# A change to a kernel

A Trainium2 kernel in raw Bass. Each change is traced through the code before it is run; then its result is given, and at the end why.

## The inputs

The reference program's inputs, by name, type and shape:

~~~text
x: float32 [8, 128, 256]
ctx_2048: float32 [8, 128, 256]
mask_BxS2_bk0: bool [8, 128]
g_xattn: float32 [4]
g_ffn: float32 [4]
L0_xattn_time_decay: float32 [256]
L0_xattn_time_first: float32 [256]
L0_ffn_Wr: float32 [8, 256]
L0_ffn_Wg: float32 [8, 176, 256]
L0_ffn_Wu: float32 [8, 176, 256]
L0_ffn_Wd: float32 [8, 256, 176]
L0_ffn_Wsg: float32 [352, 256]
L0_ffn_Wsu: float32 [352, 256]
L0_ffn_Wsd: float32 [256, 352]
L1_ffn_norm_w: float32 [256]
L1_ffn_gate_w: float32 [32, 256]
L1_ffn_w13: float32 [32, 256, 256]
L1_ffn_w2: float32 [32, 128, 256]
L1_ffn_shared_gate_w: float32 [256, 128]
L1_ffn_shared_up_w: float32 [256, 128]
L1_ffn_shared_down_w: float32 [128, 256]
L2_xattn_Wq: float32 [256, 256]
L2_xattn_Wk: float32 [256, 256]
L2_xattn_Wv: float32 [256, 256]
L2_ffn_Wg: float32 [8, 256, 256]
L2_ffn_Wu: float32 [8, 256, 256]
L2_ffn_Wd: float32 [8, 256, 256]
L2_ffn_Ga: float32 [2, 256, 64]
L2_ffn_Gb: float32 [2, 64, 256]
L2_ffn_Ua: float32 [2, 256, 64]
L2_ffn_Ub: float32 [2, 64, 256]
L2_ffn_Da: float32 [2, 256, 64]
L2_ffn_Db: float32 [2, 64, 256]
L2_ffn_Wr: float32 [256, 8]
L2_ffn_temperature: float32 [1]
L3_xattn_wq: float32 [256, 256]
L3_xattn_bq: float32 [256]
L3_xattn_wkv: float32 [512, 256]
L3_xattn_bkv: float32 [512]
L3_xattn_wp: float32 [256, 256]
L3_xattn_bp: float32 [256]
L3_ffn_router_w: float32 [8, 256]
L3_ffn_gate_w: float32 [8, 512, 256]
L3_ffn_up_w: float32 [8, 512, 256]
L3_ffn_down_w: float32 [8, 256, 512]
~~~

## The kernel

This version passes the check below. Parts that the changes do not touch are left out, as marked.

~~~python
from contextlib import ExitStack
import numpy as np
import concourse.bass as bass
from concourse import mybir
from concourse.alu_op_type import AluOpType as ALU
STAGES = 8
F32 = mybir.dt.float32
F16 = mybir.dt.float16
BF16 = mybir.dt.bfloat16
U8 = mybir.dt.uint8
ACT = mybir.ActivationFunctionType
AX = mybir.AxisListType
P = 128
B, S, D = 8, 128, 256
T = B * S
KD = D // P
HALF = T // 2
# ... lines 18 to 22 left out
E1, F1 = 32, 128
# ... lines 24 to 29 left out
NT = (NT0, NT1, NT2, NT3)
EXPERTS = (E0, E1, E2, E3)
ROUTER_AT = (0, E0, E0 + E1, E0 + E1 + E2)
# ... lines 33 to 38 stand in the diff
GOLDEN_LOWER = float(0.5 - np.log(4.0 / 3.0))
# ... lines 40 to 43 left out
ROUND = 1.5 * 2.0 ** 23
def build(nc, a, out):
    with ExitStack() as ctx:
        def sb(name, shape, dt=F32):
            return ctx.enter_context(nc.sbuf_tensor(name, shape, dt))
        sems = {}
        def sem(name, k=None):
            key = name if k is None else f"{name}_{k}"
            if key not in sems:
                sems[key] = ctx.enter_context(nc.semaphore(key))
            return sems[key]
        ps = ctx.enter_context(nc.psum_tensor("ps", [P, 8, 512], F32))
        x = sb("x", [P, B, D])
# ... lines 57 to 62 stand in the diff
        ident = sb("ident", [P, P])
        ident16 = sb("ident16", [P, P], F16)
# ... lines 65 to 71 stand in the diff
        veps = sb("veps", [P, B])
        rstd = sb("rstd", [P, B])
        rms = sb("rms", [P, B])
# ... lines 75 to 80 stand in the diff
        wdec = sb("wdec", [P, KD])
        tinv = sb("tinv", [P, 1])
        mask8 = sb("mask8", [P, B, S], U8)
        k2T = sb("k2T", [P, B, H2 // 4, S], F16)
# ... lines 85 to 105 left out
            def take(self, shape, dt=F32, rows=P):
                n = 1
                for k in shape:
                    n *= k
                words = n if dt == F32 else (n + 1) // 2
                v = arena[0:rows, self.at:self.at + words]
                self.at += words
                assert self.at <= ARENA, self.at
                if dt != F32:
                    v = v.bitcast(dt)
                if len(shape) > 1:
                    names = "abcdef"[:len(shape)]
                    v = v.rearrange(f"p ({' '.join(names)}) -> p {' '.join(names)}",
                                    **{c: k for c, k in zip(names[1:], shape[1:])})
                return v
# ... lines 121 to 123 left out
        ar = Arena()
        LW = B * SEG
# ... lines 126 to 128 left out
        wk_bb = ar.take([LW + 1])
# ... lines 130 to 136 stand in the diff
        wq_f = wb[:, 0, :].rearrange("p (w o d) -> p w o d", w=2, o=KD)
        wq_i = wb[:, 1, 0:HALF].bitcast(BF16).rearrange("p (w o d) -> p w o d", w=2, o=KD)
        wq_diag = wb[:, 1, HALF:T].rearrange("p (k o) -> p k o", k=4)
        ar = Arena()
        a1_mask = ar.take([B, S])
        a1_neg = ar.take([B, S])
        a1_p = ar.take([B, S])
        a1_pT = ar.take([B, S])
        a1_s = ar.take([6, B])
# ... lines 146 to 152 stand in the diff
        f_wT = ar.take([T], rows=E1)
# ... lines 154 to 162 left out
        m_sel = ar.take([B, E1])
        m_last = ar.take([B, E1])
        m_raw = ar.take([T], rows=E1)
        m_selT = ar.take([T], rows=E1)
        m_cum = ar.take([T], rows=E1)
# ... lines 168 to 176 stand in the diff
        ar = Arena()
        a2_q = ar.take([B, H2, DH2])
        a2_st = ar.take([B, H2, 4, DH2], F16)
        a2_qT = ar.take([2, H2 // 4, S], F16)
# ... lines 181 to 184 left out
        ar = Arena()
# ... lines 186 to 197 left out
        def bank(k):
            return ps[:, k, :]
# ... lines 200 to 205 stand in the diff
            return 2 * tiles(L)
        def slot_tiles(L, slot):
            return sum((NT[m] + 1 - slot) // 2 for m in range(L))
        def wb_loads(L, slot):
            return slot_tiles(L, slot) + (slot_tiles(1, slot) if L else 0)
        def at(n, j, per=2):
            return n if j is None else per * j + n
        def turns_before(s):
            return s if s < 7 else 6
        @block.sync
        def _(sp):
# ... lines 217 to 221 left out
            sp.dma_start(normw[:, :], a["norm_w"]).then_inc(sem("small_in"), 16)
# ... lines 223 to 227 left out
            for k in range(LORA_T):
                if k:
                    sp.wait_ge(sem("folded_out"), 16 * k)
                if k % (F2 // P) == 0:
                    if k:
                        sp.wait_ge(sem("fold_mm"), k)
                    sp.dma_start(lora[:, :, :], a["lora"][:, k * P // F2]).then_inc(sem("lora_in"), 16)
# ... lines 235 to 238 left out
            sp.dma_start(wr[:, :, :], a["wr"]).then_inc(sem("late_in"), 16)
            sp.dma_start(wq2[:, :, :], a["wq2"]).then_inc(sem("late_in"), 16)
            sp.dma_start(bq3[:, :], a["bq3"].partition_broadcast(P)).then_inc(sem("late_in"), 16)
            sp.dma_start(bp3[:, :], a["bp3"].partition_broadcast(P)).then_inc(sem("late_in"), 16)
            sp.dma_start(mask8[:, :, :].rearrange("p b s -> p (b s)"),
                         a["mask"].rearrange("b s -> (b s)").partition_broadcast(P)).then_inc(sem("late_in"), 16)
            sp.wait_ge(sem("ones"), 1)
            for L in range(2):
                sp.dma_start(routed[L][EXPERTS[L]].rearrange("(p k) -> p k", p=P), ones[:, 0:T // P]).then_inc(sem("ones_out"), 16)
            sp.wait_ge(sem("ones_out"), 16 * 2)
# ... lines 249 to 257 stand in the diff
                    sp.wait_ge(sem("wT_ready", 1), 1)
                else:
                    sp.wait_ge(sem("wT_half"), (2, None, 4, 6)[L])
# ... lines 261 to 267 stand in the diff
                sp.dma_start(wb[:, slot, :], routed[L][row].partition_broadcast(P))\
# ... lines 269 to 280 stand in the diff
                    if i >= 2:
                        w_load(a["w0"][i], i % 2, i - 1)
                        sp.wait_ge(sem("sw_done"), 2 * i - 2)
                    for lo, hi, row in PIECES[i]:
# ... lines 285 to 299 left out
            def loads_3():
                per = F3 // P
# ... lines 302 to 314 left out
            sp.wait_ge(sem("late_in"), 16 * 5)
        @block.gpsimd
        def _(pool):
            steps = [0]
            def link(ins):
                steps[0] += 1
                ins.then_inc(sem("pool_step"), 1)
                pool.wait_ge(sem("pool_step"), steps[0])
# ... lines 323 to 358 left out
            def whole_weights():
# ... lines 360 to 367 left out
                for k in range(4):
                    ins = nc.gpsimd.tensor_scalar(wq_diag[:, k, :], ident[:, :], wq_s[:, 1, k:k + 1], None, ALU.mult)
                ins.then_inc(sem("wq_diag"), 1)
            def keys_2():
                for b in range(B):
# ... lines 373 to 388 left out
                    ins = nc.gpsimd.tensor_tensor(k_st[:, sl, :, 3, :], raw, k_st[:, sl, :, 2, :], ALU.subtract)
                    ins.then_inc(sem("k2_split"), 1)
                    pool.wait_ge(sem("k2_split"), b + 1)
            def sw(L, k, half, j=None):
                loads = 32 if L == 0 else 16
                arrived = 16 * wb_loads(L, k % 2) + loads * (k // 2 + 1)
                n = halves(L) + 2 * k + half + 1
                pool.wait_ge(sem("silu_done"), at(n, j, 4))
# ... lines 397 to 403 stand in the diff
                for k in range(2):
                    for half in range(2):
                        sw(L, k, half)
                with pool.Fori(0, TURNS[L]) as j:
# ... lines 408 to 421 left out
            if STAGES > 2:
                pool.wait_ge(sem("late_in"), 16 * 5)
# ... lines 424 to 449 left out
        def _(act):
            act.wait_ge(sem("small_in"), 16 * 5)
            nc.scalar.activation(tg[:, :], gates[:, :], ACT.Tanh).then_inc(sem("tg"), 1)
            nc.scalar.activation(wdec[:, :], td[:, :], ACT.Exp).then_inc(sem("decay"), 1)
            def turned(s, dst, scale=None):
                for half in range(2):
                    act.wait_ge(sem("turn"), 2 * turns_before(s) + half + 1)
                    for c in range(KD):
                        src = bank(2 * c + half)
                        o = dst(c, half)
                        if len(o.shape) == 3:
# ... lines 461 to 466 stand in the diff
                return lambda c, half: t[:, c, half * (B // 2):(half + 1) * (B // 2), 1:SEG]
            act.wait_ge(sem("wkv_edges"), 5)
            for half in range(2):
                act.wait_ge(sem("ctxT_turn"), half + 1)
                for c in range(KD):
                    nc.scalar.activation(seg_of(ctxT)(c, half), bank(4 + 2 * c + half).rearrange("p (b s) -> p b s", b=B // 2),
                                         ACT.Copy).then_inc(sem("ctxT_ready"), 1)
# ... lines 474 to 479 left out
            for k in range(LORA_T):
# ... lines 481 to 483 left out
                nc.scalar.activation(fold_add[:, 0:2 * D], bank(4), ACT.Copy).then_inc(sem("fold_add"), 1)
                nc.scalar.activation(fold_add[:, 2 * D:3 * D], ps[:, 5, 0:D], ACT.Copy).then_inc(sem("fold_add"), 1)
# ... lines 486 to 491 left out
            for b in range(B):
# ... lines 493 to 496 left out
                nc.scalar.activation(k_raw[:, sl, :], ps[:, 6, 0:D], ACT.Copy).then_inc(sem("k2_raw"), 1)
# ... lines 498 to 508 left out
                nc.scalar.activation(k3T[:, b, :, :].rearrange("p g s -> p (g s)"), bank(4), ACT.Copy).then_inc(sem("k3_ready"), 1)
# ... lines 510 to 516 left out
            nc.scalar.activation(wscale[:, :, :].rearrange("p a b -> p (a b)"), bank(5), ACT.Copy).then_inc(sem("wi"), 1)
# ... lines 518 to 521 left out
            def wT_copy(L):
                n = EXPERTS[L]
                act.wait_ge(sem("w_turn"), L + 1)
                dst = m_raw if L == 1 else f_wT
                for h in range(2):
                    nc.scalar.activation(dst[0:n, h * HALF:(h + 1) * HALF], ps[0:n, 5 + h, :], ACT.Copy)\
                        .then_inc(sem("wT_out" if L == 1 else "wT_half"), 1)
            def silu(L, k, half, j=None):
                n = halves(L) + 2 * k + half + 1
# ... lines 531 to 576 stand in the diff
                turned(2, xT_of)
# ... lines 578 to 580 left out
                for h in range(2):
# ... lines 582 to 588 stand in the diff
                nc.scalar.activation(m_r, ps[0:E1, 0, 0:D], ACT.Copy).then_inc(sem("r_out"), 1)
            if STAGES > 4:
                turned(4, xT_of)
# ... lines 592 to 595 left out
                for b in range(B):
                    act.wait_ge(sem("q2_norm"), b + 1)
                    nc.scalar.activation(a2_st[:, b, :, 1, :], a2_q[:, b, :, :], ACT.Copy).then_inc(sem("q2_hi_act"), 1)
                for n in range(4 * B):
# ... lines 600 to 603 left out
                    nc.scalar.activation(a2_p[:, n % 2, :, :, :].rearrange("p j g s -> p (j g s)"),
# ... lines 605 to 611 stand in the diff
                                     scale=tinv[:, 0:1]).then_inc(sem("golden_tanh"), 1)
                act.wait_ge(sem("golden_dist"), 1)
                nc.scalar.activation(f_w[:, :, 0:E2], f_a, ACT.Exp, scale=-1.0 / 0.1).then_inc(sem("golden_exp"), 1)
                nc.scalar.activation(f_b, f_a, ACT.Exp, scale=-1.0 / 0.3).then_inc(sem("golden_exp"), 1)
                ffn(2)
            if STAGES > 6:
# ... lines 618 to 628 left out
                for b in range(B):
# ... lines 630 to 634 left out
                    for h in range(2):
# ... lines 636 to 638 left out
                        nc.scalar.activation(a3_pT[:, 8 * h:8 * h + 8, :].rearrange("p h s -> p (h s)"),
# ... lines 640 to 646 stand in the diff
        def _(pe):
            def turn(s, src=xn):
                for t in range(B):
                    pe.wait_ge(sem("xn_ready"), B * s + t + 1)
                    for c in range(KD):
                        last = nc.tensor.transpose(ps[:, 2 * c + t // 4, (t % 4) * S:(t % 4 + 1) * S],
# ... lines 653 to 667 stand in the diff
                pe.wait_ge(sem("w_ready"), L + 1)
                for t in range(B):
                    last = nc.tensor.transpose(ps[0:n, 5 + t // 4, (t % 4) * S:(t % 4 + 1) * S],
                                               f_w[:, t, 0:n], ident[:, :])
                if L == 1:
                    for t in range(B):
                        last = nc.tensor.transpose(ps[0:n, (7, 4)[t // 4], (t % 4) * S:(t % 4 + 1) * S],
                                                   m_sel[:, t, :], ident[:, :])
# ... lines 676 to 717 stand in the diff
                gate_up(L, 0, 1)
                turn_w(L)
                if L == 1:
# ... lines 721 to 723 left out
                    last.then_inc(sem("last_turn"), 1)
                    pe.wait_ge(sem("last_out"), 1)
# ... lines 726 to 729 left out
                    last.then_inc(sem("xs_mm"), 1)
# ... lines 731 to 740 left out
                with pe.Fori(0, TURNS[L]) as j:
                    pair(2, j)
                    pair(3, j)
                if NT[L] % 2:
# ... lines 745 to 751 stand in the diff
                    pe.wait_ge(sem("r_out"), 1)
                    for t in range(B):
                        nc.tensor.matmul(ps[:, 4 + t // 2, (t % 2) * D:(t % 2 + 1) * D], m_dropT[:, t * S:(t + 1) * S], m_r,
                                         start=False, stop=False, skip_group_check=True)
# ... lines 756 to 789 left out
            for b in range(B):
# ... lines 791 to 800 left out
                nc.tensor.matmul(bank(5), ones[0:1, :], bkv3[:, :], start=False, stop=True).then_inc(sem("kv3_mm"), 1)
# ... lines 802 to 824 left out
            for c in range(KD):
                pe.wait_ge(sem("wkv_y"), c + 1)
                if c == 0:
                    pe.wait_ge(sem("turned"), 2 * KD)
# ... lines 829 to 833 left out
            pe.wait_ge(sem("k2_ready"), B)
# ... lines 835 to 840 stand in the diff
                turn(2)
                pe.wait_ge(sem("turned"), 2 * KD * 3)
# ... lines 843 to 860 left out
            if STAGES > 4:
                turn(4)
                pe.wait_ge(sem("turned"), 2 * KD * 5)
# ... lines 864 to 979 left out
        def _(dve):
            steps = [0]
            def link(ins):
                steps[0] += 1
                ins.then_inc(sem("dve_step"), 1)
                dve.wait_ge(sem("dve_step"), steps[0])
            def layer_norm(s, signal=True):
# ... lines 987 to 989 left out
                for t in range(B):
                    ins = nc.vector.bn_aggr(mv[:, t, :], stats[:, t, :])
# ... lines 992 to 994 left out
                for t in range(B):
                    ins = nc.vector.tensor_scalar(xn[:, t, :], x[:, t, :], mv[:, t, 0:1], rstd[:, t:t + 1],
                                                  ALU.subtract, ALU.mult)
                    if signal:
                        ins.then_inc(sem("xn_ready"), 1)
# ... lines 1000 to 1003 left out
            def wkv():
# ... lines 1005 to 1007 left out
                for c in range(KD):
                    dve.wait_ge(sem("turned"), 2 * KD)
                    k = wk_k[:, c, :, :].rearrange("p b s -> p (b s)")
                    pp = wk_pp[:, 1:LW + 1]
                    before = wk_pp[:, 0:LW]
# ... lines 1013 to 1020 left out
                for c in range(KD):
# ... lines 1022 to 1030 left out
                    link(nc.vector.reciprocal(wk_d[:, 0, :], wk_d[:, 0, :]))
                    ins = nc.vector.tensor_tensor(wk_k[:, c, :, :].rearrange("p b s -> p (b s)"), wk_d[:, 0, :], wk_d[:, 1, :], ALU.mult)
# ... lines 1033 to 1041 stand in the diff
                link(ins)
# ... lines 1043 to 1052 left out
            def softmax(L):
# ... lines 1054 to 1059 left out
                nc.vector.tensor_tensor(lg, scores, spread(mx, n), ALU.subtract).then_inc(sem("router_arg"), 1)
# ... lines 1061 to 1064 left out
            def before(v):
# ... lines 1066 to 1071 left out
            def make_tri():
                link(nc.vector.memset(f_tri, 0.0))
                for e in range(1, E0):
                    ins = nc.vector.memset(f_tri[:, e, 0:e], 1.0)
                link(ins)
            def hidden(L, k, half, j=None):
# ... lines 1078 to 1087 stand in the diff
                if before:
                    e = k - 1 if j is None else 2 * j + (k - 1)
# ... lines 1090 to 1127 stand in the diff
                link(nc.vector.tensor_reduce(f_rk, f_cmp, AX.X, ALU.add))
# ... lines 1129 to 1131 left out
            if STAGES > 2:
# ... lines 1133 to 1141 left out
                nc.vector.tensor_tensor(a1_p, a1_p, spread(a1_s[:, 1, :], S), ALU.subtract).then_inc(sem("a1_arg"), 1)
# ... lines 1143 to 1147 left out
                for b in range(B):
                    ins = nc.vector.scalar_tensor_tensor(x[:, b, :], ps[:, b // 2, (b % 2) * D:(b % 2 + 1) * D],
                                                         a1_s[:, 4, b:b + 1], x[:, b, :], ALU.mult, ALU.add)
                link(ins)
            if STAGES > 3:
# ... lines 1153 to 1157 left out
                link(nc.vector.scalar_tensor_tensor(flat, xn[:, :, :].rearrange("p t d -> p (t d)"), tg[:, 5:6], flat, ALU.mult, ALU.add))
                dve.wait_ge(sem("rms"), 1)
# ... lines 1160 to 1165 stand in the diff
                nc.vector.tensor_copy(m_x[:, :, 0:E1], f_w)
                for t in range(B):
                    ins = nc.vector.max(m_top[:, t, :], f_w[:, t, :])
                link(ins)
                link(nc.vector.memset(m_top[:, :, TOP1:8], -1.0))
                for t in range(B):
                    ins = nc.vector.match_replace(m_rep[:, t, :], m_top[:, t, :], m_x[:, t, :], -2.0)
# ... lines 1173 to 1177 left out
                nc.vector.tensor_tensor(f_w, f_w, spread(f_s8[:, 4, :], E1), ALU.mult).then_inc(sem("w_ready"), 1)
                dve.wait_ge(sem("wT_out"), 4)
                link(nc.vector.tensor_tensor_scan(m_cum, m_selT, m_zero, 0.0, ALU.add, ALU.add))
                nc.vector.scalar_tensor_tensor(f_wT, m_cum, float(CAPACITY), m_raw, ALU.is_le, ALU.mult)\
                    .then_inc(sem("wT_ready", 1), 1)
                nc.vector.scalar_tensor_tensor(m_dropT, m_cum, float(CAPACITY), m_raw, ALU.is_gt, ALU.mult)\
# ... lines 1184 to 1189 stand in the diff
                groups = a2_q.rearrange("p b h d -> p (b h) d")
# ... lines 1191 to 1209 left out
                for b in range(B):
# ... lines 1211 to 1215 left out
                    ins = nc.vector.tensor_tensor(a2_o, pv[:, :, 0:DH2], a2_rc.unsqueeze(2).to_broadcast((P, H2, DH2)), ALU.mult)
                    ins.then_inc(sem("o2"), 1)
                    dve.wait_ge(sem("o2"), b + 1)
# ... lines 1219 to 1225 stand in the diff
                dve.wait_ge(sem("golden_tanh"), 1)
# ... lines 1227 to 1252 left out
            if STAGES > 6:
                def whole(src, k):
                    amax, scale, inv = (a3_s[:, k, i, :] for i in range(3))
# ... lines 1256 to 1258 left out
                    for t in range(B):
                        ins = nc.vector.tensor_scalar(a3_y[:, t, :], src[:, t, :], inv[:, t:t + 1], ROUND, ALU.mult, ALU.add)
# ... lines 1261 to 1264 left out
                def whole_out(k):
                    dve.wait_ge(sem("whole_mm", k), 1)
                    for t in range(B):
                        ins = nc.vector.scalar_tensor_tensor(a3_y[:, t, :], ps[:, t // 2, (t % 2) * D:(t % 2 + 1) * D],
# ... lines 1269 to 1281 left out
                for b in range(B):
# ... lines 1283 to 1291 left out
                    def out_3(b):
# ... lines 1293 to 1295 left out
                        for i in range(4):
                            ins = nc.vector.tensor_tensor(a3_o[:, b, :].rearrange("p (g i d) -> p i g d", i=4, d=DH3)[:, i, :, :],
                                                          pv[:, 4 * i:4 * i + 4, 0:DH3],
                                                          a3_rc[:, 4 * i:4 * i + 4].unsqueeze(2).to_broadcast((P, 4, DH3)), ALU.mult)
                        ins.then_inc(sem("o3"), 1)
# ... lines 1301 to 1307 left out
                flat = x[:, :, :].rearrange("p t d -> p (t d)")
# ... lines 1309 to 1314 stand in the diff
                link(nc.vector.tensor_tensor(f_eq, f_cmp, f_w[:, :, 0:E3].unsqueeze(2).to_broadcast((P, B, E3, E3)), ALU.mult))
# ... lines 1316 to 1325 left out
def pack_tiles(gate, up, down):
# ... lines 1327 to 1330 left out
    first = [pad(m).reshape(n, P, KD, P).transpose(0, 3, 2, 1).reshape(n, P, D) for m in (gate, up)]
# ... lines 1332 to 1359 left out
    both = np.concatenate([i["L2_xattn_Wk"], i["L2_xattn_Wv"]])
# ... lines 1361 to 1380 left out
~~~

## The check

Each version is built for the chip and then run in the instruction-level simulator with its race detector on. The run must end, and the outputs must be finite and agree with the reference within bounds. A version can fail by a data race, a semaphore race, a deadlock, NaN or inf, wrong values, a read of memory that it has not written, or a refusal by the build. The simulator fills memory that was never written with NaN and refuses most reads of bytes that still belong to an earlier tile.

## Change 1, to the kernel above

~~~diff
--- before.py
+++ after.py
@@ -33,6 +33,7 @@
 ROUTERS = E0 + E1 + E2 + E3
 TOP0, TOP1 = 2, 4
 CAPACITY = 2 * T * TOP1 // E1
+WSCALE = 64.0
 WROW = 3 * D
 LORA_E, LORA_R = 2, 64
 GOLDEN_CENTER = float(1.0 / np.e)
@@ -57,6 +58,7 @@
         xn = sb("xn", [P, B, D])
         turned_buf = sb("turned_buf", [P, KD * B * SEG])
         xT = turned_buf[:, 0:KD * T].rearrange("p (c t) -> p c t", c=KD)
+        x16 = turned_buf[:, 0:KD * T].bitcast(F16).rearrange("p (i c t) -> p i c t", i=2, c=KD)
         wk_k = turned_buf[:, :].rearrange("p (c b s) -> p c b s", c=KD, b=B)
         ctx_sb = sb("ctx_sb", [P, B, D])
         ctxT = sb("ctxT", [P, KD, B, SEG])
@@ -65,7 +67,9 @@
         identb = sb("identb", [P, P], BF16)
         gates = sb("gates", [P, 8])
         tg = sb("tg", [P, 8])
+        tg_ffn = sb("tg_ffn", [P, 8])
         wr = sb("wr", [P, KD, ROUTERS])
+        wr16 = sb("wr16", [P, 2, KD, ROUTERS], F16)
         normw = sb("normw", [P, KD])
         stats = sb("stats", [P, B, 6])
         mv = sb("mv", [P, B, 2])
@@ -75,6 +79,7 @@
         mhalf = sb("mhalf", [P, 256])
         ones = sb("ones", [P, P])
         W = sb("W", [P, 2, WROW])
+        W16 = sb("W16", [P, 2, 2, WROW], F16)
         wb = sb("wb", [P, 2, T])
         td = sb("td", [P, KD])
         tf = sb("tf", [P, KD])
@@ -130,7 +135,8 @@
         wk_d = ar.take([2, LW])
         wk_e = ar.take([KD, 4, LW])
         wk_ev = ar.take([2, LW])
-        lora = sb("lora", [LORA_R, 6, D])
+        lora = W16[0:LORA_R, :, :, :].rearrange("p a b c -> p (a b c)").bitcast(F32)\
+            .rearrange("p (k d) -> p k d", d=D)
         fold = W[:, 0, :]
         fold_add = W[:, 1, :]
         wq_s = sb("wq_s", [P, 3, 4])
@@ -146,7 +152,8 @@
         ar = Arena()
         f_s = ar.take([2, HALF])
         f_sw = ar.take([2, HALF])
-        f_h = ar.take([2, T])
+        f_h = ar.take([2, HALF])
+        f_h16 = ar.take([2, 2, T], F16)
         f_lg = ar.take([B, E1])
         f_w = ar.take([B, E1])
         f_s8 = ar.take([6, B])
@@ -168,9 +175,10 @@
         m_zero = ar.take([T], rows=E1)
         m_dropT = ar.take([T], rows=E1)
         m_lastT = ar.take([T], rows=E1)
-        m_xs = ar.take([KD, E1])
+        m_xs = ar.take([2, KD, E1], F16)
         m_ss = ar.take([1])
-        m_hs = ar.take([2, 1])
+        m_hs = ar.take([1])
+        m_hs16 = ar.take([2, 2], F16)
         m_rT = ar.take([KD, E1])
         m_r = ar.take([D], rows=E1)
         x_rms = xn
@@ -200,6 +208,7 @@
         def seq_heads(k):
             return ps[:, k, :].bitcast(F16)
         TURNS = [(NT[L] - 2) // 2 for L in range(4)]
+        MID_TURNS = TURNS[:3] + [TURNS[3] - 1]
         def tiles(L):
             return sum(NT[:L])
         def halves(L):
@@ -249,9 +258,9 @@
             def source(L, i):
                 return folded[i] if L == 2 and i < LORA_T else a[f"w{L}"][i]
             def head_loads(L):
-                if L > 0:
-                    sp.wait_ge(sem("down_done"), tiles(L))
                 for i in range(2):
+                    if L > 0:
+                        sp.wait_ge(sem("wd_lo"), tiles(L) - (NT[L - 1] + 1 - i) % 2)
                     sp.dma_start(W[:, i, :], source(L, i)).then_inc(sem("w_in", i), 16)
             def routed_out(L):
                 if L == 1:
@@ -261,7 +270,7 @@
                 sp.dma_start(routed[L][0:EXPERTS[L], :], f_wT[0:EXPERTS[L], :]).then_inc(sem("routed_out"), 16)
                 sp.wait_ge(sem("routed_out"), 16 * (L + 1))
             def w_load(src, slot, before):
-                sp.wait_ge(sem("down_done"), before)
+                sp.wait_ge(sem("wd_lo"), before)
                 sp.dma_start(W[:, slot, :], src).then_inc(sem("w_in", slot), 16)
             def wb_load(L, row, slot, before):
                 sp.wait_ge(sem("sw_done"), before)
@@ -269,12 +278,14 @@
                     .then_inc(sem("wb_in", slot), 16)
             def tile_loads(L, i, row, e=None, per=0):
                 if e is None:
-                    if i >= 2:
-                        w_load(source(L, i), i % 2, tiles(L) + i - 1)
-                    wb_load(L, row, i % 2, halves(L) + 2 * i - 2)
+                    src, before = source(L, i), tiles(L) + i - 1
+                    twice = 2 * before
                 else:
-                    w_load(a[f"w{L}"][e * per + i], i % 2, e * per + (tiles(L) + i - 1))
-                    wb_load(L, row, i % 2, e * (2 * per) + (halves(L) + 2 * i - 2))
+                    src, before = a[f"w{L}"][e * per + i], e * per + (tiles(L) + i - 1)
+                    twice = e * (2 * per) + 2 * (tiles(L) + i - 1)
+                if e is not None or i >= 2:
+                    w_load(src, i % 2, before)
+                wb_load(L, row, i % 2, twice)
             def loads_0():
                 sp.wait_ge(sem("wi"), 2)
                 for i in range(NT0):
@@ -397,7 +408,7 @@
                 if half == 0:
                     pool.wait_ge(sem("wb_in", k % 2), at(arrived, j, loads))
                 if tiles(L) + k:
-                    pool.wait_ge(sem("h_done"), at(n - 2, j, 4))
+                    pool.wait_ge(sem("h_full"), at(n - 2, j, 4))
                 nc.gpsimd.tensor_tensor(f_sw[:, half, :], f_s[:, half, :], wb[:, k % 2, half * HALF:(half + 1) * HALF],
                                         ALU.mult).then_inc(sem("sw_done"), 1)
             def ffn(L):
@@ -461,6 +472,12 @@
                             src = src.rearrange("p (b s) -> p b s", b=B // 2)
                         nc.scalar.activation(o, src, ACT.Copy, scale=1.0 if scale is None else scale(c))\
                             .then_inc(sem("turned"), 1)
+            def turned_16(s, scale=None):
+                for half in range(2):
+                    act.wait_ge(sem("turn"), 2 * turns_before(s) + half + 1)
+                    for c in range(KD):
+                        nc.scalar.activation(x16[:, 0, c, half * HALF:(half + 1) * HALF], bank(2 * c + half), ACT.Copy,
+                                             scale=1.0 if scale is None else scale(c)).then_inc(sem("turned"), 1)
             def xT_of(c, half):
                 return xT[:, c, half * HALF:(half + 1) * HALF]
             def seg_of(t):
@@ -531,46 +548,70 @@
                 act.wait_ge(sem("gu_done"), at(n, j, 4))
                 if tiles(L) + k:
                     act.wait_ge(sem("sw_done"), at(n - 2, j, 4))
-                nc.scalar.activation(f_s[:, half, :], bank(half), ACT.Silu).then_inc(sem("silu_done"), 1)
+                nc.scalar.activation(f_s[:, half, :], bank(half), ACT.Silu, scale=1.0 / WSCALE).then_inc(sem("silu_done"), 1)
+            def gu_hi(L, k, j=None):
+                act.wait_ge(sem("w_in", k % 2), at(16 * (slot_tiles(L, k % 2) + k // 2 + 1), j, 16))
+                if tiles(L) + k >= 2:
+                    act.wait_ge(sem("gu_done"), at(halves(L) + 2 * k - 2, j, 4))
+                    if L == 1 and k >= 2:
+                        act.wait_ge(sem("star_mm"), at(k - 1, j))
+                nc.scalar.activation(W16[:, k % 2, 0, 0:2 * D], W[:, k % 2, 0:2 * D], ACT.Copy, scale=WSCALE)\
+                    .then_inc(sem("wgu_hi"), 1)
+            def down_hi(L, k, j=None):
+                if tiles(L) + k >= 2:
+                    act.wait_ge(sem("down_done"), at(tiles(L) + k - 1, j))
+                nc.scalar.activation(W16[:, k % 2, 0, 2 * D:3 * D], W[:, k % 2, 2 * D:3 * D], ACT.Copy, scale=WSCALE)\
+                    .then_inc(sem("wd_hi"), 1)
+            def h_hi(L, k, half, j=None):
+                act.wait_ge(sem("h_full"), at(halves(L) + 2 * k + half + 1, j, 4))
+                if tiles(L) + k >= 2 and half == 0:
+                    act.wait_ge(sem("down_done"), at(tiles(L) + k - 1, j))
+                nc.scalar.activation(f_h16[:, k % 2, 0, half * HALF:(half + 1) * HALF], f_h[:, half, :], ACT.Copy)\
+                    .then_inc(sem("h_hi"), 1)
+            def tile(L, k, j=None, last=False, meanwhile=None):
+                down_hi(L, k, j)
+                silu(L, k, 0, j)
+                if meanwhile:
+                    meanwhile()
+                if not last:
+                    gu_hi(L, k + 1, j)
+                h_hi(L, k, 0, j)
+                silu(L, k, 1, j)
+                if L == 1 and k < E1:
+                    silu_star(k, j)
+                h_hi(L, k, 1, j)
             def silu_star(k, j=None):
                 n = k + 1
                 act.wait_ge(sem("star_mm"), at(n, j))
                 if k >= 1:
                     act.wait_ge(sem("star_done"), at(n - 1, j))
-                nc.scalar.activation(m_ss, ps[:, 0, 0:1], ACT.Silu).then_inc(sem("star_silu"), 1)
+                nc.scalar.activation(m_ss, ps[:, 0, 0:1], ACT.Silu, scale=1.0 / WSCALE).then_inc(sem("star_silu"), 1)
             def ffn(L):
-                for half in range(2):
-                    silu(L, 0, half)
-                if L != 1:
+                def meanwhile():
                     wT_copy(L)
-                else:
-                    wT_copy(1)
-                    for h, bk in ((0, 7), (1, 4)):
-                        nc.scalar.activation(m_selT[:, h * HALF:(h + 1) * HALF], ps[0:E1, bk, :], ACT.Copy)\
-                            .then_inc(sem("wT_out"), 1)
-                    act.wait_ge(sem("last_turn"), 1)
-                    nc.scalar.activation(m_last, ps[:, 5, 0:B * E1].rearrange("p (t e) -> p t e", e=E1), ACT.Copy)\
-                        .then_inc(sem("last_out"), 1)
-                    act.wait_ge(sem("xs_mm"), 1)
-                    for c in range(KD):
-                        nc.scalar.activation(m_xs[:, c, :], ps[:, 6, c * E1:(c + 1) * E1], ACT.Copy, scale=normw[:, c:c + 1])\
-                            .then_inc(sem("xs_out"), 1)
-                    silu_star(0)
-                silu(L, 1, 0)
-                silu(L, 1, 1)
-                if L == 1:
-                    silu_star(1)
-                with act.Fori(0, TURNS[L]) as j:
-                    for k in (2, 3):
-                        for half in range(2):
-                            silu(L, k, half, j)
-                        if L == 1:
-                            silu_star(k, j)
-                if NT[L] % 2:
-                    for half in range(2):
-                        silu(L, NT[L] - 1, half)
+                    if L == 1:
+                        for h, bk in ((0, 7), (1, 4)):
+                            nc.scalar.activation(m_selT[:, h * HALF:(h + 1) * HALF], ps[0:E1, bk, :], ACT.Copy)\
+                                .then_inc(sem("wT_out"), 1)
+                        act.wait_ge(sem("last_turn"), 1)
+                        nc.scalar.activation(m_last, ps[:, 5, 0:B * E1].rearrange("p (t e) -> p t e", e=E1), ACT.Copy)\
+                            .then_inc(sem("last_out"), 1)
+                        act.wait_ge(sem("xs_mm"), 1)
+                        for c in range(KD):
+                            nc.scalar.activation(m_xs[:, 0, c, :], ps[:, 6, c * E1:(c + 1) * E1], ACT.Copy, scale=normw[:, c:c + 1])\
+                                .then_inc(sem("xs_hi"), 1)
+                tile(L, 0, meanwhile=meanwhile)
+                tile(L, 1)
+                with act.Fori(0, MID_TURNS[L]) as j:
+                    tile(L, 2, j)
+                    tile(L, 3, j)
+                for k in range(2 + 2 * MID_TURNS[L], NT[L]):
+                    tile(L, k, last=(k == NT[L] - 1))
             if STAGES > 1:
-                turned(1, xT_of)
+                act.wait_ge(sem("late_in"), 16 * 5)
+                nc.scalar.activation(wr16[:, 0, :, :], wr[:, :, :], ACT.Copy).then_inc(sem("wr_hi"), 1)
+                gu_hi(0, 0)
+                turned_16(1)
                 router_exp(0)
                 ffn(0)
             if STAGES > 2:
@@ -582,7 +623,7 @@
                     nc.scalar.activation(a1_pT[:, 4 * h:4 * h + 4, :].rearrange("p b s -> p (b s)"), bank(6 + h), ACT.Copy)\
                         .then_inc(sem("a1_pT"), 1)
             if STAGES > 3:
-                turned(3, xT_of, lambda c: normw[:, c:c + 1])
+                turned_16(3, lambda c: normw[:, c:c + 1])
                 router_exp(1)
                 ffn(1)
                 act.wait_ge(sem("r_turn"), 1)
@@ -605,7 +646,8 @@
                                          ps[:, 2 * pr:2 * pr + 2, :].rearrange("p j s -> p (j s)"),
                                          ACT.Exp, scale=float(DH2) ** -0.5).then_inc(sem("p2"), 1)
             if STAGES > 5:
-                turned(5, xT_of)
+                gu_hi(2, 0)
+                turned_16(5)
                 act.wait_ge(sem("router"), 3)
                 act.wait_ge(sem("tinv"), 1)
                 nc.scalar.activation(f_lg[:, :, 0:E2], ps[:, 4, 0:B * E2].rearrange("p (t e) -> p t e", e=E2), ACT.Tanh,
@@ -640,7 +682,7 @@
                                              ps[:, 4:6, :].rearrange("p h s -> p (h s)"), ACT.Copy).then_inc(sem("p3T"), 1)
                 whole_turned(1)
             if STAGES > 7:
-                turned(7, xT_of)
+                turned_16(7)
                 router_exp(3)
                 ffn(3)
         @block.tensor
@@ -653,15 +695,17 @@
                                                    src[:, t, c * P:(c + 1) * P], ident[:, :])
                     if t % 4 == 3:
                         last.then_inc(sem("turn"), 1)
+            THREE = ((0, 0), (1, 0), (0, 1))
             def router(L, s):
                 n = EXPERTS[L]
                 for half in range(2):
-                    pe.wait_ge(sem("turned"), 2 * KD * turns_before(s) + KD * (half + 1))
+                    pe.wait_ge(sem("x_lo"), 2 * KD * L + KD * (half + 1))
                     for t in range(4 * half, 4 * half + 4):
                         for c in range(KD):
-                            last = nc.tensor.matmul(ps[:, 4, t * n:(t + 1) * n], xT[:, c, t * S:(t + 1) * S],
-                                                    wr[:, c, ROUTER_AT[L]:ROUTER_AT[L] + n],
-                                                    start=(c == 0), stop=(c == KD - 1))
+                            for i, w in THREE:
+                                last = nc.tensor.matmul(ps[:, 4, t * n:(t + 1) * n], x16[:, i, c, t * S:(t + 1) * S],
+                                                        wr16[:, w, c, ROUTER_AT[L]:ROUTER_AT[L] + n],
+                                                        start=(c == 0 and i + w == 0), stop=(c == KD - 1 and w == 1))
                 last.then_inc(sem("router"), 1)
             def turn_w(L):
                 n = EXPERTS[L]
@@ -676,42 +720,50 @@
                 last.then_inc(sem("w_turn"), 1)
             def gate_up(L, k, half, j=None):
                 if half == 0:
-                    pe.wait_ge(sem("w_in", k % 2), at(16 * (slot_tiles(L, k % 2) + k // 2 + 1), j, 16))
+                    pe.wait_ge(sem("wgu_lo"), at(tiles(L) + k + 1, j))
                 if k >= 1:
-                    pe.wait_ge(sem("h_done"), at(halves(L) + 2 * k + half - 1, j, 4))
+                    pe.wait_ge(sem("h_full"), at(halves(L) + 2 * k + half - 1, j, 4))
                     if L == 1 and half == 0:
                         pe.wait_ge(sem("star_done"), at(k, j))
                 for g in range(2):
                     for c in range(KD):
-                        last = nc.tensor.matmul(bank(2 * g + half), W[:, k % 2, g * D + c * P:g * D + (c + 1) * P],
-                                                xT[:, c, half * HALF:(half + 1) * HALF],
-                                                start=(c == 0), stop=(c == KD - 1))
+                        for i, w in THREE:
+                            last = nc.tensor.matmul(bank(2 * g + half), W16[:, k % 2, w, g * D + c * P:g * D + (c + 1) * P],
+                                                    x16[:, i, c, half * HALF:(half + 1) * HALF],
+                                                    start=(c == 0 and i + w == 0), stop=(c == KD - 1 and w == 1))
                 last.then_inc(sem("gu_done"), 1)
             def down(L, k, half, j=None, first=False, final=False):
-                pe.wait_ge(sem("h_done"), at(halves(L) + 2 * k + half + 1, j, 4))
+                if half == 0:
+                    pe.wait_ge(sem("wd_lo"), at(tiles(L) + k + 1, j))
+                pe.wait_ge(sem("h_lo"), at(halves(L) + 2 * k + half + 1, j, 4))
                 for t in range(4 * half, 4 * half + 4):
-                    last = nc.tensor.matmul(ps[:, 4 + t // 2, (t % 2) * D:(t % 2 + 1) * D],
-                                            f_h[:, k % 2, t * S:(t + 1) * S], W[:, k % 2, 2 * D:3 * D],
-                                            start=(first and t % 2 == 0), stop=final, skip_group_check=True)
+                    for w, i in THREE:
+                        last = nc.tensor.matmul(ps[:, 4 + t // 2, (t % 2) * D:(t % 2 + 1) * D],
+                                                f_h16[:, k % 2, i, t * S:(t + 1) * S], W16[:, k % 2, w, 2 * D:3 * D],
+                                                start=(first and t % 2 == 0 and i + w == 0), stop=final,
+                                                skip_group_check=True)
                 if half == 1:
                     last.then_inc(sem("down_done"), 1)
             def star(k, j=None, own=True, before=True):
-                pe.wait_ge(sem("h_done"), at(halves(1) + 2 * k + 1, j, 4))
+                pe.wait_ge(sem("h_full"), at(halves(1) + 2 * k + 1, j, 4))
                 if k == 0:
-                    pe.wait_ge(sem("xs_out"), KD)
+                    pe.wait_ge(sem("xs_lo"), KD)
                 if before:
                     pe.wait_ge(sem("star_done"), at(k, j))
-                e = k if j is None else 2 * j + k
+                e = at(k, j)
                 if own:
                     for g in range(2):
                         for c in range(KD):
-                            last = nc.tensor.matmul(ps[:, 2 * g, 0:1], W[:, k % 2, g * D + c * P:g * D + (c + 1) * P],
-                                                    m_xs[:, c, bass.ds(e, 1)],
-                                                    start=(c == 0), stop=(c == KD - 1))
+                            for w, i in THREE:
+                                last = nc.tensor.matmul(ps[:, 2 * g, 0:1], W16[:, k % 2, w, g * D + c * P:g * D + (c + 1) * P],
+                                                        m_xs[:, i, c, bass.ds(e, 1)],
+                                                        start=(c == 0 and i + w == 0), stop=(c == KD - 1 and i == 1))
                 if before:
                     for c in range(KD):
-                        last = nc.tensor.matmul(ps[:, 2, 2 + c:3 + c], W[:, (k + 1) % 2, 2 * D + c * P:2 * D + (c + 1) * P],
-                                                m_hs[:, (k + 1) % 2, :], start=True, stop=True)
+                        for w, i in THREE:
+                            last = nc.tensor.matmul(ps[:, 2, 2 + c:3 + c],
+                                                    W16[:, (k + 1) % 2, w, 2 * D + c * P:2 * D + (c + 1) * P],
+                                                    m_hs16[:, (k + 1) % 2, i:i + 1], start=(i + w == 0), stop=(i == 1))
                 last.then_inc(sem("star_mm"), 1)
             def ffn(L):
                 gate_up(L, 0, 0)
@@ -745,7 +797,7 @@
                     pair(NT[L] - 1)
                 if L == 1:
                     pe.wait_ge(sem("star_done"), E1 + 1)
-                    pe.wait_ge(sem("h_done"), halves(2))
+                    pe.wait_ge(sem("h_full"), halves(2))
                     for c in range(KD):
                         last = nc.tensor.transpose(ps[0:E1, 0, c * P:(c + 1) * P], m_rT[:, c, :], ident[:, :])
                     last.then_inc(sem("r_turn"), 1)
@@ -835,6 +887,7 @@
             if STAGES > 1:
                 pe.wait_ge(sem("late_in"), 16 * 5)
                 turn(1)
+                pe.wait_ge(sem("wr_lo"), 1)
                 router(0, 1)
                 ffn(0)
             if STAGES > 2:
@@ -1033,9 +1086,10 @@
                     ins.then_inc(sem("wkv_y"), 1)
                     dve.wait_ge(sem("wkv_y"), c + 1)
                 dve.wait_ge(sem("tg"), 1)
+                link(nc.vector.tensor_scalar(tg_ffn[:, :], tg[:, :], 1.0 / WSCALE, None, ALU.mult))
                 dve.wait_ge(sem("wkv_turn"), 1)
-                add_banks(0, 0)
-            def add_banks(first, gate):
+                add_banks(0, 0, tg)
+            def add_banks(first, gate, tg):
                 for b in range(4):
                     xs = x[:, 2 * b:2 * b + 2, :].rearrange("p t d -> p (t d)")
                     ins = nc.vector.scalar_tensor_tensor(xs, ps[:, first + b, :], tg[:, gate:gate + 1], xs, ALU.mult, ALU.add)
@@ -1078,10 +1132,28 @@
                 n = halves(L) + 2 * k + half + 1
                 dve.wait_ge(sem("sw_done"), at(n, j, 4))
                 dve.wait_ge(sem("gu_done"), at(n, j, 4))
-                if k >= 2 and half == 0:
-                    dve.wait_ge(sem("down_done"), at(tiles(L) + k - 1, j))
-                nc.vector.tensor_tensor(f_h[:, k % 2, half * HALF:(half + 1) * HALF], bank(2 + half),
-                                        f_sw[:, half, :], ALU.mult).then_inc(sem("h_done"), 1)
+                nc.vector.scalar_tensor_tensor(f_h[:, half, :], bank(2 + half), 1.0 / WSCALE, f_sw[:, half, :],
+                                               ALU.mult, ALU.mult).then_inc(sem("h_full"), 1)
+            def h_lo(L, k, half, j=None):
+                hi, lo = (f_h16[:, k % 2, i, half * HALF:(half + 1) * HALF] for i in range(2))
+                dve.wait_ge(sem("h_hi"), at(halves(L) + 2 * k + half + 1, j, 4))
+                nc.vector.tensor_tensor(lo, f_h[:, half, :], hi, ALU.subtract).then_inc(sem("h_lo"), 1)
+            def gu_lo(L, k, j=None):
+                dve.wait_ge(sem("wgu_hi"), at(tiles(L) + k + 1, j))
+                nc.vector.scalar_tensor_tensor(W16[:, k % 2, 1, 0:2 * D], W[:, k % 2, 0:2 * D], WSCALE,
+                                               W16[:, k % 2, 0, 0:2 * D], ALU.mult, ALU.subtract).then_inc(sem("wgu_lo"), 1)
+            def down_lo(L, k, j=None):
+                dve.wait_ge(sem("wd_hi"), at(tiles(L) + k + 1, j))
+                nc.vector.scalar_tensor_tensor(W16[:, k % 2, 1, 2 * D:3 * D], W[:, k % 2, 2 * D:3 * D], WSCALE,
+                                               W16[:, k % 2, 0, 2 * D:3 * D], ALU.mult, ALU.subtract).then_inc(sem("wd_lo"), 1)
+            def x_lo(s, L):
+                for half in range(2):
+                    for c in range(KD):
+                        n = KD * half + c + 1
+                        dve.wait_ge(sem("turned"), 2 * KD * turns_before(s) + n)
+                        hi, lo = (x16[:, i, c, half * HALF:(half + 1) * HALF] for i in range(2))
+                        nc.vector.scalar_tensor_tensor(lo, bank(2 * c + half), normw[:, c:c + 1] if L == 1 else 1.0, hi,
+                                                       ALU.mult, ALU.subtract).then_inc(sem("x_lo"), 1)
             def star(k, j=None, own=True, before=True):
                 n = k + 1
                 dve.wait_ge(sem("star_mm"), at(n, j))
@@ -1090,38 +1162,43 @@
                     ins = nc.vector.tensor_copy(m_rT[:, :, bass.ds(e, 1)], ps[:, 2, 2:4].unsqueeze(2))
                 if own:
                     dve.wait_ge(sem("star_silu"), at(n, j))
-                    ins = nc.vector.tensor_tensor(m_hs[:, k % 2, :], ps[:, 2, 0:1], m_ss, ALU.mult)
+                    nc.vector.scalar_tensor_tensor(m_hs, ps[:, 2, 0:1], 1.0 / WSCALE, m_ss, ALU.mult, ALU.mult)\
+                        .then_inc(sem("star_full"), 1)
+                    dve.wait_ge(sem("star_full"), at(n, j))
+                    nc.vector.tensor_copy(m_hs16[:, k % 2, 0:1], m_hs).then_inc(sem("star_hi"), 1)
+                    dve.wait_ge(sem("star_hi"), at(n, j))
+                    ins = nc.vector.tensor_tensor(m_hs16[:, k % 2, 1:2], m_hs, m_hs16[:, k % 2, 0:1], ALU.subtract)
                 ins.then_inc(sem("star_done"), 1)
+            def tile(L, k, j=None, last=False):
+                down_lo(L, k, j)
+                hidden(L, k, 0, j)
+                if not last:
+                    gu_lo(L, k + 1, j)
+                h_lo(L, k, 0, j)
+                if L == 1:
+                    star(k, j, own=(k < E1), before=(k > 0))
+                hidden(L, k, 1, j)
+                h_lo(L, k, 1, j)
             def ffn(L):
-                if L == 1:
-                    hidden(1, 0, 0)
-                    star(0, before=False)
-                    hidden(1, 0, 1)
-                    hidden(1, 1, 0)
-                    star(1)
-                    hidden(1, 1, 1)
-                else:
-                    for k in range(2):
-                        for half in range(2):
-                            hidden(L, k, half)
-                with dve.Fori(0, TURNS[L]) as j:
-                    for k in (2, 3):
-                        hidden(L, k, 0, j)
-                        if L == 1:
-                            star(k, j)
-                        hidden(L, k, 1, j)
-                if NT[L] % 2:
-                    hidden(L, NT[L] - 1, 0)
-                    star(NT[L] - 1, own=False)
-                    hidden(L, NT[L] - 1, 1)
+                tile(L, 0)
+                tile(L, 1)
+                with dve.Fori(0, MID_TURNS[L]) as j:
+                    tile(L, 2, j)
+                    tile(L, 3, j)
+                for k in range(2 + 2 * MID_TURNS[L], NT[L]):
+                    tile(L, k, last=(k == NT[L] - 1))
                 dve.wait_ge(sem("down_done"), tiles(L + 1))
-                add_banks(4, 4 + L)
+                add_banks(4, 4 + L, tg_ffn)
             dve.wait_ge(sem("x_in"), 16)
             layer_norm(0)
             weight_scales()
             wkv()
             if STAGES > 1:
+                dve.wait_ge(sem("wr_hi"), 1)
+                nc.vector.tensor_tensor(wr16[:, 1, :, :], wr[:, :, :], wr16[:, 0, :, :], ALU.subtract).then_inc(sem("wr_lo"), 1)
+                gu_lo(0, 0)
                 layer_norm(1)
+                x_lo(1, 0)
                 make_tri()
                 softmax(0)
                 before(f_w[:, :, 0:E0])
@@ -1160,6 +1237,7 @@
                 for t in range(B):
                     nc.vector.tensor_scalar(x_rms[:, t, :], xn[:, t, :], rms[:, t:t + 1], None, ALU.mult)\
                         .then_inc(sem("xn_ready"), 1)
+                x_lo(3, 1)
                 nc.vector.memset(m_zero, 0.0)
                 nc.vector.memset(m_x[:, :, E1:E1 + 8], -1.0)
                 softmax(1)
@@ -1184,6 +1262,10 @@
                     .then_inc(sem("drop_ready"), 1)
                 nc.vector.scalar_tensor_tensor(m_lastT, m_cum, float(CAPACITY), m_selT, ALU.is_equal, ALU.mult)\
                     .then_inc(sem("last_ready"), 1)
+                for c in range(KD):
+                    dve.wait_ge(sem("xs_hi"), c + 1)
+                    nc.vector.scalar_tensor_tensor(m_xs[:, 1, c, :], ps[:, 6, c * E1:(c + 1) * E1], normw[:, c:c + 1],
+                                                   m_xs[:, 0, c, :], ALU.mult, ALU.subtract).then_inc(sem("xs_lo"), 1)
                 ffn(1)
             if STAGES > 4:
                 layer_norm(4)
@@ -1219,7 +1301,9 @@
                     link(nc.vector.scalar_tensor_tensor(x[:, b, :], a2_o.rearrange("p h d -> p (h d)"), tg[:, 2:3], x[:, b, :],
                                                         ALU.mult, ALU.add))
             if STAGES > 5:
+                gu_lo(2, 0)
                 layer_norm(5)
+                x_lo(5, 2)
                 make_tri()
                 w, lg, dist, fb = f_w[:, :, 0:E2], f_lg[:, :, 0:E2], f_a, f_b
                 zone = f_rk
@@ -1309,6 +1393,7 @@
                 link(nc.vector.scalar_tensor_tensor(flat, a3_y.rearrange("p t d -> p (t d)"), tg[:, 3:4], flat, ALU.mult, ALU.add))
             if STAGES > 7:
                 layer_norm(7)
+                x_lo(7, 3)
                 make_tri()
                 softmax(3)
                 before(f_w[:, :, 0:E3])
~~~

### Trace

1. Hunks in order.
- `WSCALE = 64`; `x16`, an fp16 hi/lo view of `turned_buf`; new `tg_ffn`, `wr16`, `W16`; `lora` aliased onto `W16`.
- Arena: `f_h` shrinks to [2, HALF]; `f_h16` and `m_hs16` are new; `m_xs` becomes fp16 hi/lo; `m_hs` is one word.
- `MID_TURNS`: layer 3 loses one loop trip.
- SP: loads of `W` wait on `wd_lo` instead of `down_done`; `tile_loads` is rewritten.
- Pool: `h_done` becomes `h_full`.
- ACT: `turned_16`, `gu_hi`, `down_hi`, `h_hi`, `tile`; Silu scale 1/64; `xs_hi` copies from bank 6; `wr_hi`.
- PE: router, `gate_up`, `down`, `star` use three fp16 products and wait on `x_lo`, `wgu_lo`, `wd_lo`, `h_lo`, `xs_lo`, `wr_lo`.
- DVE: `tg_ffn`, `hidden`, `h_lo`, `gu_lo`, `down_lo`, `x_lo`, split `star`, `tile`, and the `xs_lo` loop on bank 6.

2. Shapes. `W16` is 2·2·768 fp16 = 6144 B; `lora` is 6·256 fp32 = 6144 B. `x16` has 4096 fp16 = 2·2·1024. The arena grows by about 1024 words; `ARENA` is left out, so no total can be formed. Matmul outputs stay fp32 in PSUM, and Pool gets no PSUM operand.

3. Who converts tile 0 of layers 1 and 3? Only `gu_hi(0, 0)` and `gu_hi(2, 0)` are explicit.
- The old DVE tail called `star` whenever `NT[L] % 2`, and PE waits `star_done >= E1 + 1`. So NT1 = 33 and the other layers are even.
- Even layer: `range(2 + 2*MID_TURNS, NT)` is empty, and the last trip's `tile(L, 3, j)` calls `gu_hi(L, 4, j)`. That is tile NT[L], slot 0, which is the next layer's tile 0.
- Its `w_in` wait is 16·(slot_tiles + 3) + 16·(NT/2 − 2) = 16·(slot_tiles + NT/2 + 1), the head load of the next layer.
- Layer 1 ends with k = 32 and `last=True`, hence the explicit `gu_hi(2, 0)`. Layer 3 peels its last two tiles.
- `wgu_hi`, `wgu_lo`, `wd_hi`, `wd_lo` each advance once per global tile, matching `tiles(L) + k + 1`.

4. Overwrite of `W` by DMA.
- `w_load` for tile i waits `wd_lo >= tiles + i − 1`, which is `down_lo` of tile i−2, the same slot.
- `down_lo` waited `wd_hi`. `gu_lo` of that tile precedes it in the DVE queue, which the Trainium skill's page "PSUM — Partial Sum Buffer" states is strict FIFO, and it waited `wgu_hi`.
- `head_loads(1)`: i=0 waits tiles−1 (tile NT0−2, slot 0); i=1 waits tiles.
- `head_loads(2)`: i=0 waits tiles (tile 32, slot 0); i=1 waits tiles−1 (tile 31, slot 1).
- `twice = 2*before` equals the old `halves + 2i − 2`.
- `down_hi` has no `w_in` wait; `gu_hi` of the same tile took it earlier on ACT.

5. Overwrite of `W16` and `f_h16`.
- `gu_hi(k)` waits `gu_done` of tile k−2 and, in layer 1, `star_mm >= k−1`.
- `down_hi(k)` overwrites what `star(k−1)` reads; `silu_star(k−1)` already made ACT wait `star_mm >= k`.
- `gu_hi(2, 0)` waits only `halves(2) − 2`, although tile 32 used slot 0. `silu(1, 32, 1)` waited `gu_done >= halves(2)` earlier on ACT, which covers it.
- `h_hi` waits `down_done` of tile k−2, taking over the wait removed from `hidden`. Every lo write follows its hi semaphore.
- The first `W16` write over `lora` follows ACT's `fold_add` copies, whose waits are left out.

6. `f_h` is now single-buffered per half. `hidden(k, half)` overwrites what `h_hi(k−1, half)` read; DVE waited `h_hi` inside `h_lo(k−1, half)`. The read by `h_lo` itself is ordered before the overwrite through the other half: DVE's `hidden` of that half comes after it and raises `h_full`, ACT's `h_hi` waits for that, and DVE waits that `h_hi` in the other half's `h_lo`. `h_lo` reads `f_h` through the chain `h_full`, `h_hi`.

7. Cycles, tile k.
- ACT: `down_hi`, `silu 0`, `gu_hi(k+1)`, `h_hi 0`, `silu 1`, `silu_star`, `h_hi 1`.
- DVE: `down_lo`, `hidden 0`, `gu_lo(k+1)`, `h_lo 0`, `star`, `hidden 1`, `h_lo 1`.
- `gu_hi(k+1)` needs the load of tile k+1, which needs `wd_lo` of tile k−1, already given.
- Layer 1, tile 0: `meanwhile` waits `last_turn` and `xs_mm`. DVE gives `last_ready` before its `xs_hi` waits, and `wT_out` comes first on ACT.
- The body of `pair` and the call sites of `head_loads` are left out. The printed waits form no cycle.

8. `x_lo` against `turned_16`. Both loop half outer, c inner, and n = KD·half + c + 1. The bank order is 0, 2, 1, 3. DVE reads bank `2*c + half` only after `turned` counts ACT's read of that bank, while ACT moves to a different bank. The router waits `x_lo >= 4L + 2` and `4L + 4`, so `gate_up` rewrites banks 0 to 3 after DVE has finished with them.

9. Scales and groups.
- Gate is 64×, undone by the Silu scale; up is 64×, undone in `hidden` and DVE `star`.
- Down is 64×, undone by `tg_ffn`. `m_r` comes from 64× down weights and is added to banks 4 to 7, so it carries the same factor.
- In each `THREE` loop, `start` falls on (0,0), the first product. In `down`, odd t finds cleared bits and overwrites.
- `m_hs` and `m_hs16` are chained by `star_full`, `star_hi`, `star_done`.

10. The `xs` split on bank 6.
- ACT, c = 0: reads `ps[:, 6, 0:32]`, `xs_hi` = 1. ACT, c = 1: reads `ps[:, 6, 32:64]`, `xs_hi` = 2, with no wait between them.
- DVE, c = 0: `dve.wait_ge(sem("xs_hi"), c + 1)` passes at 1, then it reads `ps[:, 6, 0:32]`.
- Is this DVE read ordered against ACT's c = 1 read? DVE has seen only `xs_hi >= 1`, and ACT never waits on `xs_lo`. No line orders them.
- DVE is already parked at that wait, since `xs_mm` depends on its `last_ready`. It is released just as ACT's second copy runs.
- Both cover all 128 partitions of bank 6. The Trainium skill's page "PSUM — Partial Sum Buffer" states that ScalarE and VectorE on one bank and quadrant collide, reads against reads and disjoint columns included.
- Unlike step 8, where each c has its own bank, both c share one bank here. In the old code only ACT read it.

11. Weighing. Counts, slots, scales and aliasing close in steps 2 to 5 and 7 to 9. The arena total is unknown. The fault shown by printed lines is step 10: two engines unordered on PSUM bank 6 at tile 0 of layer 1, on every schedule. The forecast is a data race as a bank conflict. A pass would need the detector to let two unordered reads of one bank through.

Verdict before the run: it fails with a data race (chance of passing: 30 in 100).

### Result

The version failed with a data race.

~~~text
PsumBankConflict: PSUM bank conflict (core 0): DVE READ(ps) and the earlier Activation READ(ps) both use PSUM bank 6, partitions 0-31, and nothing orders them: the earlier instruction is Activation instruction #198 and engine DVE is only synchronized with Activation instructions through #197.
Prior Instruction I-1147 : ACT Activation out=[dt.float16@arena_set+30720:[[33200, 128], [1, 32]]] in=[dt.float32@ps_set+3104:[[4096, 128], [1, 32]], 0, dt.float32@normw_set+1:[[2, 128], [1, 1]], 0] func=ActivationFunctionType.Copy  update:S[xs_hi]++1
Current Instruction I-5345 : DVE TensorScalarPtr wait:S[xs_hi]>=1 out=[dt.float16@arena_set+30752:[[33200, 128], [1, 32]]] in=[dt.float32@ps_set+3072:[[4096, 128], [1, 32]], dt.float32@normw_set:[[2, 128], [1, 1]], dt.float16@arena_set+30688:[[33200, 128], [1, 32]]] op0=AluOpType.mult reverse0=False op1=AluOpType.subtract reverse1=False apply_transpose=False is_tensor_scalar_addr=False is_scalar_tensor_tensor=True is_tensor_tensor_scan=False negate_second_output=False  update:S[xs_lo]++1
~~~

## Trying a fix

Step 10 found it: Activation #198, at `ps_set+3104`, is the c = 1 copy; DVE's c = 0 read, at `ps_set+3072`, waited only `xs_hi` >= 1, hence through #197. The wait must count both copies, `KD`; `x_lo`, with separate banks, needs no such change.

~~~diff
--- before.py
+++ after.py
@@ -1264,5 +1264,5 @@
                     .then_inc(sem("last_ready"), 1)
                 for c in range(KD):
-                    dve.wait_ge(sem("xs_hi"), c + 1)
+                    dve.wait_ge(sem("xs_hi"), KD)
                     nc.vector.scalar_tensor_tensor(m_xs[:, 1, c, :], ps[:, 6, c * E1:(c + 1) * E1], normw[:, c:c + 1],
                                                    m_xs[:, 0, c, :], ALU.mult, ALU.subtract).then_inc(sem("xs_lo"), 1)
~~~

With `xs_hi` >= `KD`, both ACT reads of bank 6 precede either DVE read. ACT's two copies wait for nothing from this DVE loop, so the longer wait closes no cycle. No space or count changes. Layer 0 has already exercised most of the split; the split `star`, the passage into layer 2 and the peeled end of layer 3 come later and may still hide a fault, with `pair` left out. A pass is likely. Chance of passing: 79 in 100.

The patched version passed the check.

The patched version passed. Its wait for `KD` puts both ScalarE copies before either VectorE read; it was not run on a chip. The patch cures the fault, and the hi/lo split stays whole. It gives up the overlap of VectorE's c = 0 work with ScalarE's c = 1 copy, which one shared bank does not allow. The wait now repeats itself at c = 1, harmlessly. The printed code shows no second place to mend.

## Why change 1 failed

The deciding rule is in the message and in the Trainium skill's page "PSUM — Partial Sum Buffer": two engines must be kept apart per bank and quadrant. Before the change ScalarE's copies stood there with no VectorE read beside them. A run on a chip can go wrong too: that page reports `PSUM_COLLISION` and wrong read data when such accesses overlap.

The trace in hindsight. Step 10 decided it. Its last sentence, that only ACT read the bank in the old code, holds for this point alone: `add_banks(4, 4 + L)` already read bank 6 on VectorE, after its wait on `down_done`.

That both versions were built and run settles the arena doubt of step 2: `take` asserts the space, so it fits. The patched version keeps the order on `f_h` from step 6 and the waits of step 7; the simulator accepts them, which settles nothing about the chip.

Step 3 inferred NT1 = 33 and even layers, with the `NT` values left out. Steps 5 and 7 rested on left-out `fold_add` waits, `pair` and the `head_loads` call sites. Step 10's link from `xs_mm` to `last_ready` was a guess that the finding did not need.

To carry over. When a change brings a second engine to a PSUM tile, to read or to write, as a hi/lo split across ScalarE and VectorE does, check whether the loop's pieces share a bank and quadrant. If they do, each access of one engine there must be ordered before or after each access of the other. A per-piece wait such as `c + 1` alone does not do that while the first engine goes on to its next piece; a wait for its last piece does, and so do separate banks.
